# A change to a kernel

A Trainium2 kernel in raw Bass. Each change is traced through the code before it is run; then its result is given, and at the end why.

## The inputs

From the reference program:

~~~python
kernel_name = 'mk_xattn_ffn_d1_seqx_r4_43d380'
~~~

The reference program's inputs, by name, type and shape:

~~~text
x: float32 [4, 512, 512]
ctx_512: float32 [4, 512, 128]
L0_xattn_W_k: float32 [128, 128]
L0_xattn_b_k: float32 [128]
L0_xattn_ln_gamma: float32 [512]
L0_xattn_ln_beta: float32 [512]
L0_ffn_Wg: float32 [8, 512, 512]
L0_ffn_Wu: float32 [8, 512, 512]
L0_ffn_Wd: float32 [8, 512, 512]
L0_ffn_Ga: float32 [2, 512, 64]
L0_ffn_Gb: float32 [2, 64, 512]
L0_ffn_Ua: float32 [2, 512, 64]
L0_ffn_Ub: float32 [2, 64, 512]
L0_ffn_Da: float32 [2, 512, 64]
L0_ffn_Db: float32 [2, 64, 512]
L0_ffn_Wr: float32 [512, 8]
L0_ffn_temperature: float32 [1]
~~~

## The kernel

This version passes the check below. Parts that the changes do not touch are left out, as marked.

~~~python
import math
from contextlib import ExitStack
import concourse.bass as bass
from concourse import mybir
B, S, D = 4, 512, 512
C = 128
E, F, R = 8, 512, 64
P = 128
KT = D // P
FT = F // P
TT = S // P
NBLK = B
LORA_EXPERTS = 2
POSITIONS = E
PLAIN = E - LORA_EXPERTS
PAIRS = ((0, 1), (2, 3))
FIRST_HALF = -1
EARLIER = FT
UNIT_CREDIT = 2
BLOCK_CREDIT = 4
GOLDEN_CENTER = 1.0 / math.e
GOLDEN_LOWER = 0.5 - math.log(4.0 / 3.0)
Z_LOWER = math.log(GOLDEN_LOWER / (1.0 - GOLDEN_LOWER))
Z_UPPER = 2.0 ** -23
SCALE = 512.0 ** -0.5
LN_EPS = 1e-5
SIM_EPS = 1e-6
EPS_OF_VAR = SIM_EPS / SCALE ** 2
# ... lines 29 to 34 stand in the diff
QUADS = [(k, which, m) for k in range(SWAP + 1) for which in (GATE, UP) for m in range(2)] \
    + [(k - (which == DOWN), which, m) for k in range(SWAP + 1, STEPS) for which in (GATE, DOWN, UP) for m in range(2)]
NUMBER = {quad: n for n, quad in enumerate(QUADS)}
FINISHED = [which != DOWN and SWAP < k for k, which, m in QUADS]
FIRST_STORED, LAST_STORED = 4, 4 * SWAP
B11, T1, B22, T2, T3, B21, T4 = range(7)
OPERAND = {1: B11, 5: T1, 6: T2, 3: B22, 2: B21, 7: T3, 4: T4}
BANK_B, BANK_C = 1, 2
COMBO = {1: 2, 2: 3, 3: 7, 4: 1, 5: 4, 6: 5, 7: 6}
C12, C11, C22, C21 = 0, 1, 2, 3
DOWN_ORDER = (0, 2, 1, 3)
LORA_JOBS = ((0, 2), (0, 0), (0, 1), (1, 2), (1, 0), (1, 1))
HALF = S // 2
FIRST, SECOND, WHOLE = slice(0, HALF), slice(HALF, S), slice(0, S)
def xattn_ffn_kernel(nc, x, xT, ctxT, wkT, bk, gamma, beta, wg, wu, wd, loraT, lora, wr, temperature, out):
    fp32 = mybir.dt.float32
    f32r = mybir.dt.float32r
    ALU = mybir.AluOpType
    ACT = mybir.ActivationFunctionType
    AX = mybir.AxisListType
    with ExitStack() as ctx:
        def sb(name, shape, dt=fp32):
            return ctx.enter_context(nc.sbuf_tensor(name, shape, dt))
        def sem(name):
            return ctx.enter_context(nc.semaphore(name))
        arena_at = nc.sbuf_base + (-nc.sbuf_base) % 32
        arena = sb("arena", [P, (32 + 64 + 72 + 16 + 16) * 256])
        KB = 1024
        def at(name, kb, shape, dt=fp32):
            return nc.alloc_sbuf_tensor_at(name, shape, dt, offset=arena_at + int(kb * KB))
        xacc = at("xacc", 0, [P, B * TT * D])
        xT_hi = at("xT_hi", 32, [P, B * KT * S], f32r)
        xn_first = at("xn_first", 48, [P, TT, S])
        xT_lo = at("xT_lo", 64, [P, B * KT * S], f32r)
        first_raw_all = at("first_raw_all", 64, [P, B * KT * S])
        kvT_hi, kvT_lo, outT_hi, outT_lo = (at(name, kb, [P, S], f32r) for name, kb in
                                            (("kvT_hi", 56), ("kvT_lo", 58), ("outT_hi", 60), ("outT_lo", 62)))
        w_raw = at("w_raw", 96, [P, 3, 4, 512])
        w_hi = at("w_hi", 120, [P, 3, 4, 512], f32r)
        w_lo = at("w_lo", 144, [P, 3, 4, 512], f32r)
        mid_hi = at("mid_hi", 168, [P, FT, S], f32r)
        mid_lo = at("mid_lo", 176, [P, FT, S], f32r)
        silu = at("silu", 184, [P, 2, S])
        mid = at("mid", 188, [P, 2, S])
        zt = at("zt", 192, [P, TT, S])
        acc_t = at("acc_t", 0, [P, FT, 2, S])
        rw_rows = at("rw_rows", 24, [P, 2, S])
        down_u2 = at("down_u2", 28, [P, S])
# ... lines 83 to 114 left out
        rw_spill = nc.dram_tensor("rw_spill", [2, TT, E, P], fp32, kind="Internal").ap()
# ... lines 116 to 118 left out
        wr_sb = sb("wr_sb", [P, KT, E])
# ... lines 120 to 123 left out
        wr_split = sb("wr_split", [P, KT, 2 * E], f32r)
        small_ident = sb("small_ident", [2 * E, 2 * E])
        neg_half = sb("neg_half", [P, TT])
        below = sb("below", [P, E, E], mybir.dt.bfloat16)
# ... lines 128 to 138 left out
        z = sb("z", [P, TT, E])
        dist = sb("dist", [P, TT, E])
        tanh_z = sb("tanh_z", [P, TT, E])
        w_zone = sb("w_zone", [P, TT, E])
        fb = sb("fb", [P, TT, E])
        rank = sb("rank", [P, TT, E])
        beats = sb("beats", [P, TT, E, E], mybir.dt.uint8)
        ties = sb("ties", [P, TT, E, E], mybir.dt.uint8)
        rsums = sb("rsums", [P, 2, TT])
        rw = sb("rw", [P, B * TT * E])
# ... lines 149 to 155 left out
        logitsT_early = in_raw(8, 1)[0:2 * E, :]
        logitsT_last = in_raw(4, 1)[0:2 * E, :]
# ... lines 158 to 163 left out
        tiles = ctx.enter_context(nc.psum_tensor("tiles", [P, 4, 512], fp32))
        gate_up = ctx.enter_context(nc.psum_tensor("gate_up", [P, 4, 512], fp32))
# ... lines 166 to 221 left out
        logitsT_mm = sem("logitsT_mm")
        logitsT_read = sem("logitsT_read")
        logits_mm = sem("logits_mm")
        logits_read = sem("logits_read")
# ... lines 226 to 288 left out
        def logitsT_of(a):
            return logitsT_last if a == B - 1 else logitsT_early
# ... lines 291 to 334 left out
        def down_bank(d):
            return tiles[:, 3 * (d % 2), :]
# ... lines 337 to 341 left out
        def gate_bank(j):
            return gate_up[:, 3 * (j % 2), :]
# ... lines 344 to 347 left out
        def _(sp):
# ... lines 349 to 471 left out
            for k in range(1, SWAP + 1):
# ... lines 473 to 498 left out
                if k == SWAP - 1:
                    sp.wait_ge(rw_turned_copied, 1)
                    sp.dma_start(rw_spill.rearrange("b t e p -> (b t e) p"), rw_turned[0:2 * TT * E, :]).then_inc(rw_stored, 16)
# ... lines 502 to 535 left out
        def _(pool):
# ... lines 537 to 544 left out
            nc.gpsimd.affine_select(out=below[:, :, :], in_=below[:, :, :], compare_op=ALU.is_gt, fill=0.0,
                                    base=0, pattern=[[1, E], [-1, E]], channel_multiplier=0).then_inc(masks_made, 1)
            nc.gpsimd.affine_select(out=small_ident[:, :], in_=small_ident[:, :], compare_op=ALU.not_equal, fill=1.0,
                                    base=0, pattern=[[-1, 2 * E]], channel_multiplier=1).then_inc(masks_made, 1)
# ... lines 549 to 607 left out
            def first_expert(n, tokens=WHOLE):
# ... lines 609 to 611 left out
                if tokens == SECOND:
# ... lines 613 to 620 left out
            first_expert(0, SECOND)
# ... lines 622 to 644 left out
        def _(act):
# ... lines 646 to 665 left out
            def unit_silu(n, f, tokens):
# ... lines 667 to 669 left out
                nc.scalar.activation(silu[:, f % 2, tokens], gate_up[:, 2 * (f % 2), tokens], ACT.Silu)\
# ... lines 671 to 684 left out
            def copy_kv(a):
                act.wait_ge(kv_mm, 2 * a + 1)
                act.wait_ge(out_mm, 2 * a)
                nc.scalar.activation(kv, gate_up[:, 2, :].rearrange("p (j d) -> p j d", j=4), ACT.Copy, scale=1.0 / S)\
                  .then_inc(kv_ready, 1)
            def copy_kvT(a):
                act.wait_ge(kv_mm, 2 * a + 2)
                reach(act, sim_mm, a * TT)
                nc.scalar.activation(kvT, gate_up[:, 3, :], ACT.Identity, bias=bk_col[:, 0:1]).then_inc(kvT_ready, 1)
            def copy_outT(a, banks, hs=range(2)):
                for h in hs:
                    act.wait_ge(out_mm, 2 * a + h + 1)
                    nc.scalar.activation(outT[:, h * HALF:(h + 1) * HALF], banks[:, OUT_BANK[h], 0:HALF], ACT.Copy)\
# ... lines 698 to 705 left out
            def router_functions(a):
                act.wait_ge(logits_read, a + 1)
                nc.scalar.activation(tanh_z[:, :, :], z[:, :, :], ACT.Tanh, scale=0.5).then_inc(router_act, 1)
                act.wait_ge(router_act, 4 * a + 1)
                nc.scalar.activation(dist[:, :, :], tanh_z[:, :, :], ACT.Abs, scale=0.5, bias=half_less_center[:, 0:1])\
                  .then_inc(router_act, 1)
                act.wait_ge(router_act, 4 * a + 2)
                nc.scalar.activation(w_zone[:, :, :], dist[:, :, :], ACT.Exp, scale=-1.0 / 0.1).then_inc(router_act, 1)
                nc.scalar.activation(fb[:, :, :], dist[:, :, :], ACT.Exp, scale=-1.0 / 0.3).then_inc(router_act, 1)
# ... lines 715 to 724 left out
                    else:
                        act.wait_ge(transposed, a * TT)
                nc.scalar.activation(xn(a, t), tile_of(a, t), ACT.Identity, scale=rstd[:, 2, t:t + 1], bias=shift[:, t:t + 1])\
                  .then_inc(xn_ready, 1)
            def x_high_part(a, t, bank):
                act.wait_ge(transposed, a * TT + t + 1)
                nc.scalar.activation(block_of(xT_hi, a)[:, :, t * P:(t + 1) * P],
                                     bank.rearrange("p (k i) -> p k i", k=KT), ACT.Copy).then_inc(xT_hi_ready, 1)
            def lora_high_parts(q):
                act.wait_ge(lora_loaded, 80 * q + 80)
                nc.scalar.activation(lora_a_split[:, :], lora_a[:, :], ACT.Copy).then_inc(lora_hi, 1)
                nc.scalar.activation(lora_b_hi[:, :], lora_b[:, :], ACT.Copy).then_inc(lora_hi, 1)
            act.wait_ge(bk_loaded, 16)
            copy_kvT(0)
            copy_outT(0, tiles)
            act.wait_ge(const_loaded, 64)
            nc.scalar.activation(wr_split[:, :, 0:E], wr_sb[:, :, :], ACT.Copy).then_inc(wr_hi_made, 1)
            center_context(1)
            exps(0, PAIRS[0])
            split_first_quarter(0).then_inc(first_hi_made, 1)
            copy_kv(1)
            split_first_quarter(1).then_inc(w_hi_made, 1)
            copy_kvT(1)
            act.wait_ge(gu_loaded[1], 32)
            split_gate_up(0, 1, first_raw)
            copy_outT(1, gate_up, (0,))
            for t in PAIRS[0]:
                normalise(0, t, True, 1)
            copy_outT(1, gate_up, (1,))
            for t in PAIRS[0]:
                x_high_part(0, t, tiles[:, SIM_BANK[t], :])
            act.wait_ge(gu_loaded[2], 32)
            split_gate_up(0, 2, first_raw)
            exps(0, PAIRS[1])
            unit(FIRST_HALF, 0, FIRST)
            split_gate_up(0, 3, first_raw)
            unit(FIRST_HALF, 1, FIRST)
            for t in PAIRS[1]:
                normalise(0, t, True, 2)
            unit(FIRST_HALF, 2, FIRST)
            for t in PAIRS[1]:
                x_high_part(0, t, tiles[:, SIM_BANK[t], :])
            unit(FIRST_HALF, FT - 1, FIRST)
            scores_high_parts(1)
            act.wait_ge(d_loaded, 16)
            split_down(first_raw)
            act.wait_ge(center_made, 1)
            def first_expert(n, more, tokens=WHOLE):
# ... lines 773 to 779 stand in the diff
                if more:
                    copy_kv(n + 2)
                    copy_kvT(n + 2)
                if tokens == SECOND:
                    exps(n + 1, PAIRS[0])
# ... lines 785 to 790 stand in the diff
                    unit_silu(n, 3, tokens)
                    normalise(n + 1, 0, more, n + 3)
                    unit_high_part(n, 3, tokens)
                else:
                    unit(n, 3, tokens)
                    normalise(n + 1, 0, more, n + 3)
                for t in range(1, TT):
                    normalise(n + 1, t, more, n + 3)
                for t in range(TT):
                    x_high_part(n + 1, t, gate_up[:, t, :])
            first_expert(0, True, SECOND)
            first_expert(1, True)
            first_expert(B - 2, False)
            unit(B - 1, 0)
            unit(B - 1, 1)
            router_functions(B - 1)
            def t_high_part(to, source, made):
                act.wait_ge(t_made, made)
                nc.scalar.activation(to, source, ACT.Copy).then_inc(t_hi_made, 1)
            t_high_part(xT_hi[:, KT * S:KT * S + 2 * S], t3_sum[:, :], 2)
            act.wait_ge(logits_mm, B)
            t_high_part(tx_hi[:, 2, :], tx_sum[:, 2, :], 3)
            unit(B - 1, 2)
            def piece_high_part(n):
                if not FINISHED[n]:
                    act.wait_ge(piece_summed[n % 3], 4 * raw_in_slot(n))
                    nc.scalar.activation(piece_hi[n % 3][:, :, :], piece[n % 3][:, 1:8, :], ACT.Copy)\
                       .then_inc(piece_hi_made, 1)
            def wd_high_part(k):
                act.wait_ge(wd_loaded, 16 * plain_step(k) + 16)
                nc.scalar.activation(wd_hi[:, :, :], wd_raw[:, :, :], ACT.Copy).then_inc(wd_hi_made, 1)
            def copy_p1(j):
                act.wait_ge(p_mm[1], j + 1)
                if j % 4 in (1, 2):
                    act.wait_ge(gates_made, 8 * (j // 4) + 4 * (j % 4 - 1) + C11 + 1)
                else:
                    reach(act, mids_made, mids_before(j))
                nc.scalar.activation(gate_up[:, BANK_C, :], gate_bank(j), ACT.Copy).then_inc(s1_made, 1)
            def copy_p5(j):
                act.wait_ge(p_mm[5], j + 1)
                reach(act, c_made[C22], j)
                nc.scalar.activation(p5_sb[:, :], gate_up[:, BANK_B, :], ACT.Copy).then_inc(p5_made, 1)
            def copy_u2(j):
                act.wait_ge(p_mm[6], j + 1)
                reach(act, c_made[C12], j)
                nc.scalar.activation(u2_sb, rows_of(gate_bank(j)), ACT.Copy).then_inc(u2_made, 1)
            def gate_silu(k, m, c):
                j = 4 * k + m
# ... lines 839 to 841 left out
                elif c == C11:
                    act.wait_ge(p_mm[2], j + 1)
                    nc.scalar.activation(gates[m][:, c, :], gate_up[:, BANK_C, :], ACT.Silu).then_inc(gates_made, 1)
# ... lines 845 to 858 left out
            def copy_q1(d):
# ... lines 860 to 862 left out
                nc.scalar.activation(tiles[:, BANK_C, :], down_bank(d), ACT.Copy).then_inc(q_copied, 1)
            def copy_q5(d):
# ... lines 865 to 867 left out
                nc.scalar.activation(down_p5[:, :], tiles[:, BANK_B, :], ACT.Copy).then_inc(q_copied, 1)
# ... lines 869 to 893 left out
            for k in range(SWAP + 1):
# ... lines 895 to 973 left out
                if k == SWAP - 1:
                    act.wait_ge(rw_turned_mm, 1)
                    nc.scalar.activation(rw_turned[0:2 * TT * E, :], tiles[0:2 * TT * E, 0, 0:P], ACT.Copy)\
# ... lines 977 to 1043 left out
        def _(dve):
# ... lines 1045 to 1091 left out
                    nc.vector.bn_stats(bn[:, t, :], tile_of(a, t)).then_inc(bn_done[0], 1)
                spread(0, mv1, a, EPS_OF_VAR, EPS_OF_VAR * LN_EPS)
            def scores_low_parts(a):
                for i, (lo, full, hi) in enumerate(((kvT_lo, kvT, kvT_hi), (outT_lo, outT, outT_hi))):
                    dve.wait_ge(scores_hi, 2 * (a - 1) + i + 1)
                    nc.vector.tensor_tensor(lo[:, :], full, plain(hi[:, :]), ALU.subtract).then_inc(scores_lo, 1)
            def sim_scores(a, logits_of=None):
                for t in range(TT):
                    dve.wait_ge(sim_mm, a * TT + t + 1)
                    if t == 0:
                        dve.wait_ge(var_ready[0], a + 2)
                        set_eps(1, 0, 0.0)
                    if t == TT - 1 and logits_of is not None:
                        read_logits(logits_of, gate_up)
                    nc.vector.bn_stats(bn[:, t, :], tiles[:, SIM_BANK[t], :]).then_inc(bn_done[1], 1)
                spread(1, mv2, a, 1.0, 0.0, plus=0)
                read_scores(range(TT))
            def read_scores(ts):
                for t in ts:
                    nc.vector.scalar_tensor_tensor(zt[:, t, :], tiles[:, SIM_BANK[t], :], mv2[:, t, 0:1], gamma_sb[:, :],
                                                   ALU.subtract, ALU.mult).then_inc(sim_read, 1)
            def sim_norm(a, pair, rstd_count=None):
                dve.wait_ge(rstd_ready[1], a + 2 if rstd_count is None else rstd_count)
                for t in pair:
                    dve.wait_ge(sim_read, a * TT + t + 1)
                    nc.vector.scalar_tensor_tensor(zt[:, t, :], zt[:, t, :], rstd[:, 1, t:t + 1], beta_sb[:, :],
                                                   ALU.mult, ALU.add).then_inc(z_ready, 1)
            def row_maxima(a, pair):
                for t in pair:
                    dve.wait_ge(z_ready, a * TT + t + 1)
                    nc.vector.tensor_reduce(negmax[:, t:t + 1], zt[:, t, :], AX.X, ALU.max, negate=True)\
                      .then_inc(max_ready, 1)
            def add_attention(a, ts=range(TT)):
                for t in ts:
                    dve.wait_ge(exp_done, a * TT + t + 1)
                    nc.vector.reciprocal(rsum[:, t:t + 1], esum[:, t:t + 1]).then_inc(rsum_ready, 1)
                    dve.wait_ge(rsum_ready, a * TT + t + 1)
                    nc.vector.scalar_tensor_tensor(tile_of(a, t), zt[:, t, :], rsum[:, t:t + 1], tile_of(a, t),
                                                   ALU.mult, ALU.add).then_inc(x2_ready, 1)
            def ln2_stats(a):
                dve.wait_ge(x2_ready, a * TT + TT)
                set_eps(2, 0, LN_EPS)
                for t in range(TT):
                    nc.vector.bn_stats(bn[:, t, :], tile_of(a, t)).then_inc(bn_done[2], 1)
                spread(2, mv3, a, 1.0, LN_EPS)
            def read_logitsT(a, banks):
                dve.wait_ge(logitsT_mm, a + 1)
                nc.vector.tensor_scalar(logitsT_of(a), banks[0:2 * E, 2, :], inv_temp[0:2 * E, 0:1], None, ALU.mult)\
# ... lines 1140 to 1146 stand in the diff
                def step(ins):
                    ins.then_inc(router_dve, 1)
                    count[0] += 1
                    dve.wait_ge(router_dve, a * ROUTER_STEPS + count[0])
                def over_experts(v):
                    return v[:, :, None].broadcast_to([P, TT, E])
                dve.wait_ge(logits_read, a + 1)
                dve.wait_ge(router_act, 4 * a + 4)
                step(nc.vector.scalar_tensor_tensor(w_zone[:, :, :], z[:, :, :], Z_LOWER, w_zone[:, :, :],
                                                    ALU.is_ge, ALU.mult))
                step(nc.vector.scalar_tensor_tensor(w_zone[:, :, :], z[:, :, :], Z_UPPER, w_zone[:, :, :],
                                                    ALU.is_le, ALU.mult))
                step(nc.vector.tensor_reduce(rsums[:, 0, :], w_zone[:, :, :], AX.X, ALU.add))
                mine = fb[:, :, :, None].broadcast_to([P, TT, E, E])
                other = fb[:, :, None, :].broadcast_to([P, TT, E, E])
                step(nc.vector.tensor_tensor(beats[:, :, :, :], other, mine, ALU.is_gt))
                step(nc.vector.tensor_tensor(ties[:, :, :, :], other, mine, ALU.is_equal))
                step(nc.vector.tensor_tensor(ties[:, :, :, :], ties[:, :, :, :],
                                             below[:, None, :, :].broadcast_to([P, TT, E, E]), ALU.mult))
                step(nc.vector.tensor_tensor(beats[:, :, :, :], beats[:, :, :, :], ties[:, :, :, :], ALU.add))
                step(nc.vector.tensor_reduce(rank[:, :, :], beats[:, :, :, :], AX.X, ALU.add))
                step(nc.vector.scalar_tensor_tensor(fb[:, :, :], rank[:, :, :], 2.0, fb[:, :, :], ALU.is_lt, ALU.mult))
                step(nc.vector.scalar_tensor_tensor(fb[:, :, :], over_experts(rsums[:, 0, :]), 1e-8, fb[:, :, :],
                                                    ALU.is_lt, ALU.mult))
                step(nc.vector.tensor_tensor(w_zone[:, :, :], w_zone[:, :, :], fb[:, :, :], ALU.add))
                step(nc.vector.tensor_reduce(rsums[:, 1, :], w_zone[:, :, :], AX.X, ALU.add))
                step(nc.vector.tensor_scalar(rsums[:, 1, :], rsums[:, 1, :], 1e-8, None, ALU.max))
                step(nc.vector.reciprocal(rsums[:, 1, :], rsums[:, 1, :]))
                assert count[0] == ROUTER_STEPS
                for first, last, to in ((LORA_EXPERTS, E, 0), (0, LORA_EXPERTS, PLAIN)):
                    ins = nc.vector.tensor_tensor(
                        rw[:, bass.ds(a * TT * E, TT * E)].rearrange("p (t e) -> p t e", t=TT)[:, :, to:to + last - first],
                        w_zone[:, :, first:last], rsums[:, 1, :, None].broadcast_to([P, TT, last - first]), ALU.mult)
                ins.then_inc(rw_ready, 1)
            def unit(n, f, tokens=WHOLE):
                u = n * FT + f + EARLIER
                dve.wait_ge(silu_made, u + 1)
                dve.wait_ge(lo_made, u - 1 + UNIT_CREDIT)
                nc.vector.tensor_tensor(mid[:, f % 2, tokens], silu[:, f % 2, tokens], gate_up[:, 2 * (f % 2) + 1, tokens],
                                        ALU.mult).then_inc(mid_made, 1)
            def accumulate(n, b, s):
                for t in range(TT):
                    dve.wait_ge(down_mm, n * TT + t + 1 + BLOCK_CREDIT)
                    nc.vector.scalar_tensor_tensor(tile_of(b, t), tiles[:, t, :],
                                                   rw[:, bass.ds((b * TT + t) * E + s, 1)], tile_of(b, t),
                                                   ALU.mult, ALU.add).then_inc(acc_done, 1)
            def first_low_part(m, f):
# ... lines 1194 to 1205 left out
            def add_lora(job):
                dve.wait_ge(lora_mm, job + 1)
                for h in range(2):
                    part = lora_w[:, 2 * h:2 * h + 2, :]
                    nc.vector.tensor_tensor(part, part, tiles[:, 2 * h:2 * h + 2, :], ALU.add).then_inc(lora_added, 1)
# ... lines 1211 to 1243 left out
            def combine(k, which, m, c):
                j = 4 * k + 2 * which + m
                target = c_target(k, which, m, c)
                if c == C12:
                    dve.wait_ge(u2_made, j + 1)
                    dve.wait_ge(p_mm[3], j + 1)
                    ins = nc.vector.tensor_tensor(rows_of(target), u2_sb, rows_of(gate_up[:, BANK_B, :]), ALU.add)
# ... lines 1251 to 1255 left out
            def make_mid(k, m, c):
# ... lines 1257 to 1264 left out
                elif c == C11:
                    dve.wait_ge(p_mm[2], j + 1)
                    ins = nc.vector.tensor_tensor(target, gates[m][:, c, :], gate_up[:, BANK_C, :], ALU.mult)
# ... lines 1268 to 1271 left out
            def add_down(k, h):
                b, s = 2 * (k // SWAP) + h, 1 + k % SWAP
                for t in range(TT):
# ... lines 1275 to 1277 left out
                    nc.vector.scalar_tensor_tensor(tile_of(b, t), tiles[:, t, :],
                                                   rw[:, (b * TT + t) * E + s:(b * TT + t) * E + s + 1], tile_of(b, t),
# ... lines 1280 to 1344 left out
            def add_c12(d):
                dve.wait_ge(q_mm, q_done(3, d))
                dve.wait_ge(q_added, q_add("u2", d))
                add_to_turned(d, C12, tiles[:, BANK_B, :])
            def add_c11(d):
# ... lines 1350 to 1352 left out
                add_to_turned(d, C11, tiles[:, BANK_C, :])
# ... lines 1354 to 1362 left out
            def add_turned_back(h):
                dve.wait_ge(acc_loaded, 16)
                for t in range(TT):
                    dve.wait_ge(back_mm, 4 * h + t + 1)
                    nc.vector.tensor_tensor(tile_of(2 + h, t), tile_of(2 + h, t), tiles[:, t, :], ALU.add).then_inc(back_added, 1)
            def lora_b_low_part(job):
                nc.vector.tensor_tensor(lora_b_lo[:, :], lora_b[:, :], plain(lora_b_hi[:, :]), ALU.subtract)\
                  .then_inc(lora_b_split_done, 1)
            first_context_sum()
            dve.wait_ge(ctx_sum_made, 1)
            nc.vector.tensor_scalar(ctx_centered, ctxT_sb, float(S), neg_ctx_sum[:, 0:1], ALU.mult, ALU.add)\
              .then_inc(ctx_centered_made, 1)
            dve.wait_ge(kv_mm, 1)
            nc.vector.tensor_scalar(kv, gate_up[:, 2, :].rearrange("p (j d) -> p j d", j=4), 1.0 / S, None, ALU.mult)\
              .then_inc(kv_ready, 1)
            def scores_of(t):
                return tiles[:, SIM_BANK[t], :]
            def x_of(t):
                return tile_of(0, t)
            half_stats(0, 0, mv1, EPS_OF_VAR, EPS_OF_VAR * LN_EPS, x_of)
            half_stats(1, 0, mv1, EPS_OF_VAR, EPS_OF_VAR * LN_EPS, x_of)
            half_stats(0, 1, mv2, 1.0, 0.0, scores_of, plus=0)
            dve.wait_ge(const_loaded, 64)
            read_scores(PAIRS[0])
            sim_norm(0, PAIRS[0], 1)
            row_maxima(0, PAIRS[0])
            add_attention(0, PAIRS[0])
            half_stats(0, 2, mv3, 1.0, LN_EPS, x_of)
            half_stats(1, 1, mv2, 1.0, 0.0, scores_of, plus=0)
            read_scores(PAIRS[1])
            sim_norm(0, PAIRS[1], 2)
            for t in PAIRS[0]:
                x_low_part(0, t, scores_of(t))
            row_maxima(0, PAIRS[1])
            nc.vector.reciprocal(inv_temp[:, :], temp_sb[:, :]).then_inc(inv_temp_made, 1)
            dve.wait_ge(wr_hi_made, 1)
            nc.vector.tensor_tensor(wr_split[:, :, E:2 * E], wr_sb[:, :, :], plain(wr_split[:, :, 0:E]), ALU.subtract)\
              .then_inc(wr_split_done, 1)
            first_up_low_part(2)
            add_attention(0, PAIRS[1])
            unit(FIRST_HALF, 0, FIRST)
            half_stats(1, 2, mv3, 1.0, LN_EPS, x_of)
            unit(FIRST_HALF, 1, FIRST)
            first_gate_low_part(3)
            first_up_low_part(3)
            unit(FIRST_HALF, 2, FIRST)
            for t in PAIRS[1]:
                x_low_part(0, t, scores_of(t))
            unit(FIRST_HALF, 3, FIRST)
            dve.wait_ge(inv_temp_made, 1)
            dve.wait_ge(w_rest_ready, 2)
            def first_expert(n, more, tokens=WHOLE):
                a = n + 1
# ... lines 1416 to 1422 stand in the diff
                row_maxima(a, PAIRS[0])
                if tokens == WHOLE:
                    unit(n, 1, tokens)
                sim_norm(a, PAIRS[1])
                row_maxima(a, PAIRS[1])
# ... lines 1428 to 1433 stand in the diff
                    ln2_stats(a)
                unit(n, 3, tokens)
                if more:
                    scores_low_parts(a + 1)
                dve.wait_ge(w_gu_ready, 3)
                dve.wait_ge(w_d_ready, 1)
                for t in range(TT):
                    x_low_part(a, t, gate_up[:, t, :])
                router(n)
                dve.wait_ge(rw_ready, n + 1)
                accumulate(n, n, 0)
            first_expert(0, True, SECOND)
            first_expert(1, True)
            first_expert(B - 2, False)
            dve.wait_ge(sim_mm, B * TT)
            x_sum(0, 1, 0)
            x_sum(1, 0, 0)
            dve.wait_ge(sums_made, 2)
            difference(tx_sum[:, 1, :], tx_sum[:, 0, :], tx_sum[:, 1, :])
            unit(B - 1, 0)
            read_logitsT(B - 1, tiles)
            dve.wait_ge(transposed, B * TT)
            x_sum(2, 1, 2)
            dve.wait_ge(sums_made, 3)
            difference(t3_sum[:, :], tx_sum[:, 2, :], tx_sum[:, 0, :])
            unit(B - 1, 1)
            dve.wait_ge(t_made, 2)
            difference(tx_sum[:, 2, :], tx_sum[:, 2, :], tx_sum[:, 1, :])
            read_logits(B - 1, tiles)
            x_sum(0, 0, 2)
            router(B - 1)
            unit(B - 1, 2)
            dve.wait_ge(sums_made, 4)
            dve.wait_ge(t_made, 3)
            difference(tx_sum[:, 0, :], tx_sum[:, 0, :], tx_sum[:, 2, :])
            piece_sums(0)
            t_low_part(1, xT_lo[:, t3], t3_sum[:, :], xT_hi[:, t3])
            t_low_part(2, tx_lo[:, 2, :], tx_sum[:, 2, :], tx_hi[:, 2, :])
            unit(B - 1, 3)
            t_low_part(3, tx_lo[:, 1, :], tx_sum[:, 1, :], tx_hi[:, 1, :])
            piece_low_part(0)
            piece_sums(1)
            t_low_part(4, tx_lo[:, 0, :], tx_sum[:, 0, :], tx_hi[:, 0, :])
            piece_low_part(1)
            dve.wait_ge(rw_ready, B)
            accumulate(B - 1, B - 1, 0)
            def operands_of_first(k):
                combine(k, UP, 0, C12)
# ... lines 1482 to 1698 left out
        def _(pe):
            pe.sem_inc(down_mm, BLOCK_CREDIT)
            def three_passes(dst, w_h, w_l, x_h, x_l, first, last):
                nc.tensor.matmul(dst, w_h, x_h, start=first, stop=False)
                nc.tensor.matmul(dst, w_h, x_l, start=False, stop=False)
                return nc.tensor.matmul(dst, w_l, x_h, start=False, stop=last)
            def project_kv(a):
                pe.wait_ge(ctx_centered_made, a + 1)
                for j in range(4):
                    ins = nc.tensor.matmul(gate_up[:, 2, j * C:(j + 1) * C], ctx_centered[:, j * P:(j + 1) * P], wkT_sb,
                                           start=True, stop=True)
                ins.then_inc(kv_mm, 1)
            def project_kvT(a):
                nc.tensor.matmul(gate_up[:, 3, :], wkT_sb, ctxT_sb, start=True, stop=True).then_inc(kv_mm, 1)
            def transpose_tile(dst, src):
                for k in range(KT):
                    ins = nc.tensor.transpose(dst[:, k * P:(k + 1) * P], src[:, k * P:(k + 1) * P], ident[:, :])
                ins.then_inc(transposed, 1)
            def x_times_kv(a, h, banks):
                if a < 2:
                    pe.wait_ge(xT_half_loaded[h], 16 * a + 16)
                else:
                    pe.wait_ge(xT_loaded, 16 * (a - 1))
                pe.wait_ge(kv_ready, a + 1)
                for j in range(4):
                    ins = nc.tensor.matmul(banks[:, OUT_BANK[h], 0:HALF], kv[:, j, :],
                                           x_cols[:, j, h * HALF:(h + 1) * HALF], start=(j == 0), stop=(j == 3))
                ins.then_inc(out_mm, 1)
            def scores(a, t):
                pe.wait_ge(kvT_ready, a + 1)
                pe.wait_ge(outT_ready, 2 * a + (1 if t < 2 else 2))
                nc.tensor.matmul(tiles[:, SIM_BANK[t], :], outT[:, t * P:(t + 1) * P], kvT, start=True, stop=True)\
                  .then_inc(sim_mm, 1)
            def split_scores(a, t):
                if a == 1:
                    pe.wait_ge(first_scores_lo, 2)
                else:
                    pe.wait_ge(scores_lo, 2 * (a - 1))
                toks = slice(t * P, (t + 1) * P)
                three_passes(tiles[:, SIM_BANK[t], :], outT_hi[:, toks], outT_lo[:, toks], kvT_hi[:, :], kvT_lo[:, :],
                             True, True).then_inc(sim_mm, 1)
            def transpose_x2(a, t, bank):
                pe.wait_ge(xn_ready, a * TT + t + 1)
                transpose_tile(bank, xn(a, t))
            def route(a, banks):
                for k in range(KT):
                    nc.tensor.matmul(banks[0:2 * E, 2, :], wr_split[:, k, :], block_of(xT_hi, a)[:, k, :],
                                     start=(k == 0), stop=False)
                    ins = nc.tensor.matmul(banks[0:2 * E, 2, :], wr_split[:, k, :], block_of(xT_lo, a)[:, k, :],
                                           start=False, stop=(k == KT - 1))
                ins.then_inc(logitsT_mm, 1)
# ... lines 1750 to 1756 stand in the diff
                pe.wait_ge(mid_made, FIRST_HALF * FT + f - 1 + EARLIER + UNIT_CREDIT)
                pe.wait_ge(w_hi_made, f + 1)
                p = f % 2
                cols = slice(f * P, (f + 1) * P)
                x_hi, x_lo = block_of(xT_hi, 0), block_of(xT_lo, 0)
                for m in range(2):
                    dst = gate_up[:, 2 * p + m, FIRST]
                    for k in range(KT):
                        nc.tensor.matmul(dst, w_hi[:, m, k, cols], x_hi[:, k, FIRST], start=(k == 0), stop=False)
                        nc.tensor.matmul(dst, w_hi[:, m, k, cols], x_lo[:, k, FIRST], start=False, stop=False)
                if f < 3:
                    pe.wait_ge(w_gu_ready, f + 1)
                if f >= 2:
                    pe.wait_ge(w_rest_ready, f - 1)
                for m in range(2):
                    for k in range(KT):
                        ins = nc.tensor.matmul(gate_up[:, 2 * p + m, FIRST], w_lo[:, m, k, cols], x_hi[:, k, FIRST],
                                               start=False, stop=(k == KT - 1))
                ins.then_inc(gu_mm, 1)
            def unit(n, b, f, tokens=WHOLE, tiles_made=None):
                pe.wait_ge(mid_made, n * FT + f - 1 + EARLIER + UNIT_CREDIT)
                p = f % 2
                cols = slice(f * P, (f + 1) * P)
                x_hi, x_lo = block_of(xT_hi, b), block_of(xT_lo, b)
                if tiles_made is not None:
                    pe.wait_ge(xT_hi_ready, tiles_made)
                    reach(pe, xT_lo_ready, tiles_made - 2)
                for m in range(2):
                    dst = gate_up[:, 2 * p + m, tokens]
                    for k in range(KT):
                        nc.tensor.matmul(dst, w_hi[:, m, k, cols], x_hi[:, k, tokens], start=(k == 0), stop=False)
                        nc.tensor.matmul(dst, w_lo[:, m, k, cols], x_hi[:, k, tokens], start=False, stop=False)
                if tiles_made is not None:
                    pe.wait_ge(xT_lo_ready, tiles_made)
                for m in range(2):
                    for k in range(KT):
                        ins = nc.tensor.matmul(gate_up[:, 2 * p + m, tokens], w_hi[:, m, k, cols], x_lo[:, k, tokens],
                                               start=False, stop=(k == KT - 1))
                ins.then_inc(gu_mm, 1)
            def down(n, f):
                pe.wait_ge(lo_made, n * FT + f + 1 + EARLIER + UNIT_CREDIT)
                for t in range(TT):
                    if f == 0:
                        pe.wait_ge(acc_done, n * TT + t + 1)
                    toks = slice(t * P, (t + 1) * P)
                    ins = three_passes(tiles[:, t, :], mid_hi[:, f, toks], mid_lo[:, f, toks],
                                       w_hi[:, 2, f, :], w_lo[:, 2, f, :], f == 0, f == FT - 1)
                    if f == FT - 1:
                        ins.then_inc(down_mm, 1)
            def low_rank(job):
# ... lines 1807 to 1812 left out
                for k in range(4):
                    rows = slice(k * P, (k + 1) * P)
                    nc.tensor.matmul(tiles[:, k, :], lora_a_split[:, rows], lora_b_hi[:, :], start=True, stop=False)
                    ins = nc.tensor.matmul(tiles[:, k, :], lora_a_split[:, rows], lora_b_lo[:, :], start=False, stop=True)
# ... lines 1817 to 1846 left out
            def down_quad(d):
# ... lines 1848 to 1856 left out
                down_product(d, 5, tiles[:, BANK_B, :], first=True)
# ... lines 1858 to 1864 left out
                down_product(d, 3, tiles[:, BANK_B, :], last=True)
                down_product(d, 2, tiles[:, BANK_C, :], last=True)
                pe.wait_ge(q_copied, q_copy(6, d))
                down_product(d, 7, down_bank(d))
            def turn_rw():
# ... lines 1870 to 1872 left out
                nc.tensor.transpose(tiles[0:2 * TT * E, 0, 0:P], rw[:, 2 * TT * E:4 * TT * E], late_ident[:, :])\
                  .then_inc(rw_turned_mm, 1)
            def turn_back(h):
                if h == 0:
                    pe.wait_ge(q_added, q_add("c21", 2 * (STEPS - 1 - SWAP) - 1))
                for t in range(TT):
                    if h == 1:
                        pe.wait_ge(back_added, t + 1)
                    for q in range(FT):
                        ins = nc.tensor.transpose(tiles[:, t, q * P:(q + 1) * P], acc_t[:, q, h, t * P:(t + 1) * P],
                                                  late_ident[:, :])
                    ins.then_inc(back_mm, 1)
            def quad(j, pending, down_pending=None):
# ... lines 1886 to 1907 left out
                product(j, 5, gate_up[:, BANK_B, :], first=True)
# ... lines 1909 to 1921 left out
                product(j, 3, gate_up[:, BANK_B, :], last=True)
                if swap:
                    pe.wait_ge(x_again[2], 32)
                product(j, 2, gate_up[:, BANK_C, :], last=True)
# ... lines 1926 to 1933 left out
            def down_half(k, h, pending):
# ... lines 1935 to 1940 left out
                for i, f in enumerate(DOWN_ORDER):
                    pe.wait_ge(mids_lo_made, 8 * plain_step(k) + 2 * i + 2 - h)
                    for t in range(TT):
                        if i == 0 and h == 0 and k == STEPS - 1:
                            pe.wait_ge(back_added, 4 + t + 1)
                        elif i == 0 and r > 0:
                            pe.wait_ge(d_added, 4 * (r - 1) + t + 1)
                        toks = slice(t * P, (t + 1) * P)
                        ins = three_passes(tiles[:, t, :], mids_hi[h][:, f, toks], mids_lo[h][:, f, toks],
                                           wd_hi[:, f, :], wd_lo[:, f, :], i == 0, i == FT - 1)
                        if i == FT - 1:
                            ins.then_inc(d_mm, 1)
                    if i == 0 and pending is not None:
                        fourth(pending)
            pe.wait_ge(zeros_made, 1)
            for i in range(8):
                nc.tensor.matmul(gate_up[:, 0, 0:P], zt[:, 0, 0:P], zt[:, 0, 0:P], start=True, stop=True)
            pe.wait_ge(wk_loaded, 16)
            pe.wait_ge(ctx_loaded, 16)
            project_kv(0)
            project_kvT(0)
            for h in range(2):
                x_times_kv(0, h, tiles)
                for t in PAIRS[h]:
                    scores(0, t)
            project_kv(1)
            project_kvT(1)
            for h in range(2):
                x_times_kv(1, h, gate_up)
            pe.wait_ge(masks_made, 3)
            for t in PAIRS[0]:
                pe.wait_ge(sim_read, t + 1)
                transpose_x2(0, t, tiles[:, SIM_BANK[t], :])
            pe.wait_ge(outT_ready, 4)
            pe.wait_ge(kvT_ready, 2)
            pe.wait_ge(w_gu_ready, 1)
            unit(FIRST_HALF, 0, 0, FIRST, 2)
            for f in range(1, FT):
                if f == FT - 1:
                    for t in PAIRS[1]:
                        pe.wait_ge(sim_read, t + 1)
                        transpose_x2(0, t, tiles[:, SIM_BANK[t], :])
                first_half_unit(f)
            def first_expert(n, more, tokens=WHOLE):
                a = n + 1
                unit(n, n, 0, tokens, n * TT + TT)
                pe.wait_ge(wr_split_done, 1)
                pe.wait_ge(mid_made, n * FT + EARLIER + UNIT_CREDIT)
                route(n, gate_up)
                pe.wait_ge(acc_done, n * TT + BLOCK_CREDIT)
                split_scores(a, 0)
# ... lines 1992 to 1999 stand in the diff
                    pe.wait_ge(mid_made, n * FT + 2 + EARLIER + UNIT_CREDIT)
                    pe.wait_ge(ctx_loaded, 16 * a + 32)
                    project_kv(a + 1)
                    project_kvT(a + 1)
# ... lines 2004 to 2013 stand in the diff
                down(n, 1)
                pe.wait_ge(mid_made, a * FT + EARLIER + UNIT_CREDIT)
                for t in range(TT):
                    transpose_x2(a, t, gate_up[:, t, :])
                down(n, 2)
                down(n, 3)
            first_expert(0, True, SECOND)
            first_expert(1, True)
            first_expert(B - 2, False)
            unit(B - 1, B - 1, 0, tiles_made=B * TT)
            pe.wait_ge(acc_done, (B - 1) * TT + BLOCK_CREDIT)
            route(B - 1, tiles)
            unit(B - 1, B - 1, 1)
            logits(B - 1, tiles)
            unit(B - 1, B - 1, 2)
            unit(B - 1, B - 1, 3)
            pe.wait_ge(logits_read, B)
            for f in range(FT):
                down(B - 1, f)
            pe.wait_ge(mid_made, EARLIER + B * FT + UNIT_CREDIT)
            for k in range(SWAP + 1):
                j = 4 * k
                if k == 0:
                    quad(j, False)
                    quad(j + 1, True)
                    quad(j + 2, True)
                elif k == SWAP:
                    down_half(k - 1, 0, j - 1)
                    quad(j, False)
                    down_half(k - 1, 1, j)
                    quad(j + 1, False)
                    quad(j + 2, True)
                else:
                    quad(j, True)
                    down_half(k - 1, 0, j)
                    quad(j + 1, False)
                    down_half(k - 1, 1, j + 1)
                    quad(j + 2, False)
                if k < len(LORA_JOBS):
                    low_rank(k)
                if k == SWAP - 1:
                    turn_rw()
                quad(j + 3, True)
            for k in range(SWAP + 1, STEPS):
                j, d = 4 * k, 2 * (k - SWAP - 1)
                quad(j, True)
                quad(j + 1, True)
                down_quad(d)
# ... lines 2062 to 2099 left out
~~~

## The check

Each version is built for the chip and then run in the instruction-level simulator with its race detector on. The run must end, and the outputs must be finite and agree with the reference within bounds. A version can fail by a data race, a semaphore race, a deadlock, NaN or inf, wrong values, a read of memory that it has not written, or a refusal by the build. The simulator fills memory that was never written with NaN and refuses most reads of bytes that still belong to an earlier tile.

## Change 1, to the kernel above

~~~diff
--- before.py
+++ after.py
@@ -29,6 +29,7 @@
 ROUTER_STEPS = 14
 OUT_BANK = [0, 1]
 SIM_BANK = [2, 3, 0, 1]
+LOGITS_BANK = 3
 STEPS = 2 * (POSITIONS - 1)
 SWAP = POSITIONS - 1
 GATE, UP, DOWN = 0, 1, 2
@@ -773,7 +774,8 @@
                 if more:
                     center_context(n + 2)
                 unit(n, 0, tokens)
-                router_functions(n)
+                if not more:
+                    router_functions(n)
                 unit(n, 1, tokens)
                 if tokens == WHOLE:
                     exps(n + 1, PAIRS[0])
@@ -785,6 +787,7 @@
                 exps(n + 1, PAIRS[1])
                 if more:
                     copy_outT(n + 2, tiles)
+                    router_functions(n)
                     scores_high_parts(n + 2)
                 unit(n, 2, tokens)
                 if tokens == SECOND:
@@ -1140,7 +1143,7 @@
                   .then_inc(logitsT_read, 1)
             def read_logits(a, banks):
                 dve.wait_ge(logits_mm, a + 1)
-                nc.vector.tensor_reduce(z[:, :, :], banks[:, 3, 0:TT * 2 * E].rearrange("p (t h e) -> p t e h", t=TT, h=2),
+                nc.vector.tensor_reduce(z[:, :, :], banks[:, LOGITS_BANK, 0:TT * 2 * E].rearrange("p (t h e) -> p t e h", t=TT, h=2),
                                         AX.X, ALU.add).then_inc(logits_read, 1)
             def router(a):
                 count = [0]
@@ -1416,7 +1419,7 @@
                 x_stats(a)
                 unit(n, 0, tokens)
                 read_logitsT(n, gate_up)
-                sim_scores(a, logits_of=n)
+                sim_scores(a, logits_of=None if more else n)
                 if tokens == SECOND:
                     unit(n, 1, tokens)
                 sim_norm(a, PAIRS[0])
@@ -1428,6 +1431,9 @@
                 add_attention(a)
                 if tokens == SECOND:
                     ln2_stats(a)
+                if more:
+                    read_logits(n, tiles)
+                if tokens == SECOND:
                     unit(n, 2, tokens)
                 else:
                     unit(n, 2, tokens)
@@ -1750,7 +1756,7 @@
             def logits(a, banks):
                 pe.wait_ge(logitsT_read, a + 1)
                 for t in range(TT):
-                    ins = nc.tensor.transpose(banks[:, 3, t * 2 * E:(t + 1) * 2 * E], logitsT_of(a)[:, t * P:(t + 1) * P],
+                    ins = nc.tensor.transpose(banks[:, LOGITS_BANK, t * 2 * E:(t + 1) * 2 * E], logitsT_of(a)[:, t * P:(t + 1) * P],
                                               small_ident[:, :])
                 ins.then_inc(logits_mm, 1)
             def first_half_unit(f):
@@ -1992,8 +1998,10 @@
                 split_scores(a, 1)
                 split_scores(a, 2)
                 split_scores(a, 3)
-                logits(n, gate_up)
-                pe.wait_ge(logits_read, n + 1)
+                if not more:
+                    logits(n, gate_up)
+                    pe.wait_ge(logits_read, n + 1)
+                pe.wait_ge(logitsT_read, n + 1)
                 unit(n, n, 1, tokens)
                 unit(n, n, 2, tokens)
                 if more:
@@ -2004,10 +2012,12 @@
                     pe.wait_ge(sim_read, a * TT + TT)
                     for h in range(2):
                         x_times_kv(a + 1, h, tiles)
+                    logits(n, tiles)
                     pe.wait_ge(kvT_ready, a + 2)
                 unit(n, n, 3, tokens)
                 if more:
                     pe.wait_ge(outT_ready, 2 * a + 4)
+                    pe.wait_ge(logits_read, n + 1)
                 pe.wait_ge(w_d_ready, 1)
                 pe.wait_ge(sim_read, a * TT + TT)
                 down(n, 0)
~~~

### Trace

1. The diff, hunk by hunk.
 - Constants: new `LOGITS_BANK = 3`.
 - ACT `first_expert`: `router_functions(n)` stays before `unit(n, 1)` only when `more` is false.
 - ACT, second hunk: for `more`, `router_functions(n)` sits between `copy_outT(n + 2, tiles)` and `scores_high_parts(n + 2)`. It uses `z`, `tanh_z`, `dist`, `w_zone`, `fb`, `router_act`.
 - DVE `read_logits`: index 3 becomes `LOGITS_BANK`.
 - DVE `sim_scores(a, logits_of=None if more else n)`.
 - DVE: for `more`, `read_logits(n, tiles)` goes after `add_attention` (and after `ln2_stats` for SECOND), before `unit(n, 2)`.
 - PE `logits`: index 3 becomes `LOGITS_BANK`.
 - PE: `logits(n, gate_up)` and its `logits_read` wait become conditional; a `logitsT_read` wait is added before unit 1.
 - PE: `logits(n, tiles)` follows `x_times_kv(a + 1, ...)`, and `logits_read >= n+1` is waited before `down(n, 0)`.

2. Constants and calls. `LOGITS_BANK` is 3, the former literal. The calls are n=0 (more, SECOND), n=1 (more, WHOLE), n=2 (not more). For n=2, PE still writes `gate_up` bank 3 and DVE reads it with `logits_of=2` in the t=3 trip of `sim_scores`. ACT keeps its old place. The extra `logitsT_read >= 3` is already met, because `logits` waits on it. The later `read_logits(B - 1, tiles)` pairs with `logits(B - 1, tiles)`. This path closes.

3. Does unit 1 overwrite `gate_up` bank 2 while DVE still reads the routed logits? `route(n, gate_up)` writes `banks[0:2 * E, 2, :]`, and `unit(n, n, 1)` writes banks 2 and 3. `read_logitsT` increments `logitsT_read` on its `tensor_scalar`, and PE now runs `pe.wait_ge(logitsT_read, n + 1)` before unit 1. For n=0 the value is 1, for n=1 it is 2. Bank 3 of `gate_up` no longer holds logits in these trips. The removed wait is replaced.

4. Did the removed `logits_read` wait protect anything else near unit 1 or the projections? The earlier readers of banks 2 and 3 are x high and low parts. `unit(n, n, 0, tokens, n * TT + TT)` waits for both `xT_hi_ready` and `xT_lo_ready` at that count. Unit 2 writes banks 0 and 1 after `mid_made` covers unit 0. The projections write banks 2 and 3 after `mid_made >= n*FT + 2 + EARLIER + UNIT_CREDIT`: at n=0 that is 8, which with 2 credits and 6 mids covers unit (0,1), number 5. Closed by that wait.

5. Is `tiles` bank 3 free when the transposes arrive? `SIM_BANK = [2, 3, 0, 1]` puts scores of tile 1 there. DVE reads it with `bn_stats` and `read_scores`, the latter incrementing `sim_read`. PE has `pe.wait_ge(sim_read, a * TT + TT)`, which is 8 at n=0 and 12 at n=1. All four `read_scores` follow all `bn_stats` reads; `spread` consumes the statistics between them. ACT's concurrent `copy_outT` reads banks `OUT_BANK = [0, 1]`, different banks. Per the Trainium skill's PSUM page, different banks do not collide. PE's own product in banks 0 and 1 has its own zero regions.

6. Operand legality. Each transpose takes a 16-partition slice of `logitsT`, 128 columns wide, to 128 partitions by 16 fp32 columns. Four fill columns 0 to 63 of the bank. `small_ident` is 16x16. PE waited `masks_made >= 3` before this. The shape is that of the last-block call. The reduce reads those same 64 columns after `logits_mm`. There is one PSUM input and an SBUF output, so it is legal.

7. Does anything overwrite bank 3 before the reduce ends? Next on PE is unit 3, in `gate_up`. Then come `outT_ready` and `pe.wait_ge(logits_read, n + 1)`, and only then `down(n, 0)`, which writes `tiles[:, 3, :]`. The reduce itself increments `logits_read`. Closed.

8. Deadlock, n=0. ACT gets to `copy_kv(2)` and `copy_kvT(2)` after unit 1, then exps of both pairs, `copy_outT(2)`, then waits `logits_read >= 1`. DVE does x stats, unit 0, `read_logitsT`, scores, unit 1, norms, `add_attention(1)`, `ln2_stats(1)`, then waits `logits_mm >= 1`. PE needs for `logits(0, tiles)`: `mid_made` through unit 1 (DVE, earlier), `sim_read` 8 (DVE, earlier), and `kv_ready` 3 (ACT, earlier). `add_attention` needs `exp_done`, incremented before ACT's router wait. `copy_outT` needs `out_mm` 6, issued by PE before the transposes. No cycle appears among the printed waits.

9. Deadlock, n=1. ACT runs unit 1 before `exps(2, PAIRS[0])`; DVE does `row_maxima(a, PAIRS[0])`, then unit 1, then the second pair. ACT's `copy_kv(3)` follows exps of pair 0 and does not wait on logits. PE reaches `x_times_kv(3, h, tiles)` and increments `out_mm` to 8, then transposes. DVE reads, ACT passes at `logits_read >= 2`, then ACT and DVE do unit 2. PE's unit 3 needs mids only through unit 1. PE's next block before `down` is `logits_read >= 2`, then mids and low parts that ACT, DVE and Pool make later. The order is consistent. The xT and ctx loads are issued in lines left out; whether any waits on `logits_read` cannot be read.

10. Router buffers. `router_functions(1)` overwrites `tanh_z`, `dist`, `w_zone` and `fb` after `logits_read >= 2`. DVE issues that reduce after `dve.wait_ge(rw_ready, n + 1)` of block 0, so `router(0)` has finished reading `w_zone` and `fb`, and `z` as well. The internal waits `4a+1`, `4a+2` and the router's `4a+4` keep their counts. DVE `router(n)` still comes after units 2 and 3 and the x low parts, long after ACT's new position. `fb` and `w_zone` have no other printed user between.

11. `logits_mm` and `logits_read` counts. Each block contributes one increment in order: tiles, tiles, gate_up, tiles. No double read occurs, since `sim_scores` receives None when `more`. With None, the branch `logits_of is not None` is skipped and `bn_stats` still runs.

12. Lifetime of `logitsT_early = in_raw(8, 1)`. It is written by `read_logitsT(n)` and is now read by PE after the next kv projection and x products. The next DVE rewrite, `read_logitsT(n+1)`, follows `read_logits(n)`, which waited for `logits_mm`, so that pair is ordered. The question is whether `kv`, `kvT`, `outT`, a ctx load or an xT load shares those 2 KiB. In particular `copy_kv(n+2)`, `copy_kvT(n+2)` or a prefetch could now land before the transposes. The definitions of those views and `in_raw` are left out; nothing printed shows an overlap, so the point stays a residual risk.

13. Intermediate ordering on ACT: `copy_outT(n+2)` writes `outT`, and `scores_high_parts` reads it later. The inserted functions read only `z` and small tiles. DVE `scores_low_parts(a + 1)` waits on `scores_hi`, which ACT still produces before unit 2. No starvation results.

14. Weighing. No printed line gives a fault. The riskiest new access is the transposes' write to `tiles` bank 3. It is closed before by `pe.wait_ge(sim_read, a * TT + TT)` and after by `pe.wait_ge(logits_read, n + 1)`. The unseen placement of `logitsT_early` is the remaining doubt. The forecast is a pass.

Verdict before the run: it passes the check (chance of passing: 80 in 100).

### Result

The version passed the check. It also gave the right result on a Trainium2 chip.

## Why change 1 passed

A near version failed with a data race:

~~~text
PsumBankConflict: PSUM bank conflict (core 0): DVE READ(gate_up) and the earlier PE WRITE(gate_up) both use PSUM bank 6, partitions 0-31, and nothing orders them: the earlier instruction is PE instruction #202 and engine DVE is only synchronized with PE instructions through #182.
Prior Instruction I-5384 :  PE Matmult out=[dt.float32@gate_up_set+1280:[[2048, 128], [1, 256]]] in=[dt.float32r@xT_hi_50_set+1792:[[8192, 128], [1, 256]], dt.float32r@w_lo_60_set+1664:[[6144, 128], [1, 128]]] start_tensor_calc=False stop_tensor_calc=False tile_size=(128, 128) tile_position=(0, 0) 
[cut]
~~~

From that version to this one:

~~~diff
--- before.py
+++ after.py
@@ -2002,4 +2002,5 @@
                     logits(n, gate_up)
                     pe.wait_ge(logits_read, n + 1)
+                pe.wait_ge(logitsT_read, n + 1)
                 unit(n, n, 1, tokens)
                 unit(n, n, 2, tokens)
~~~

The logits now leave `gate_up` for `tiles` when `more` holds, so PE no longer passes `logits(n, gate_up)` and its `logits_read` wait before `unit(n, n, 1, tokens)`. Those lines also ordered unit 1 after `read_logitsT`, because `logits` begins with a wait on `logitsT_read`. `route(n, gate_up)` fills `banks[0:2 * E, 2, :]`, DVE reads that bank in `read_logitsT`, and unit 1 writes banks 2 and 3.

The added `pe.wait_ge(logitsT_read, n + 1)` restores the order: the `tensor_scalar` itself increments that semaphore.

The near version lacked only this line. Its message names PSUM bank 6. With `tiles` as banks 0 to 3, this is `gate_up` bank 2; offset 1280 is 2 x 512 + 256, the SECOND columns. The `w_lo` offset 1664 is 3 x 512 + 128, so m=0, k=3, f=1: unit 1 of `first_expert(0, True, SECOND)`. The DVE read is likely `read_logitsT`, since the message prints no operands for it.

The deciding rule is in the message and in the Trainium skill's PSUM page: two engines must be kept apart on one bank and quadrant. In the moved path, `pe.wait_ge(sim_read, a * TT + TT)` frees `tiles` bank 3 before the transposes, and `logits_read` holds back `down(n, 0)` until the reduce is done.

The trace in hindsight. The forecast was right. Step 3 decided it: it saw that unit 1 reuses the bank `read_logitsT` reads and found the new wait. Step 4 is false for n=0 in "The earlier readers of banks 2 and 3 are x high and low parts": there those parts read `tiles`, and the last readers of `gate_up` banks 2 and 3 are those of `unit(FIRST_HALF, 3, FIRST)`. They are covered by `mid_made >= 6`, which is 2 credits and 4 mids. Steps 9 and 12 left open the load waits and the placement of `logitsT_early`, on left-out lines. The run reports no deadlock and no race there, and the chip run gave the right result.

To carry over. When a PE product and its wait are moved later, list what the wait at the start of that product also ordered; here the next matmuls into the routed bank needed `logitsT_read` waited on its own.
